# A change to a kernel

A Trainium2 kernel in raw Bass. Each change is traced through the code before it is run; then its result is given, and at the end why.

## The inputs

From the reference program:

~~~python
kernel_name = 'mk_gnn_preln_d1_gnn_r8_da88e5'
~~~

The reference program's inputs, by name, type and shape:

~~~text
x: float32 [12500, 128]
src: int32 [412500]
dst: int32 [412500]
edge_attr_64: float32 [412500, 64]
L0_gnn_Wn: float32 [128, 128]
L0_gnn_bn: float32 [128]
L0_gnn_Wq: float32 [128, 128]
L0_gnn_bq: float32 [128]
L0_gnn_Wk: float32 [128, 128]
L0_gnn_bk: float32 [128]
L0_gnn_Wv: float32 [128, 128]
L0_gnn_bv: float32 [128]
L0_gnn_We: float32 [64, 128]
L0_gnn_be: float32 [128]
L0_gnn_A1: float32 [384, 128]
L0_gnn_b1: float32 [128]
L0_gnn_A2: float32 [128, 8]
L0_gnn_b2: float32 [8]
L0_gnn_gamma: float32 [128]
L0_gnn_beta: float32 [128]
~~~

## The kernel

This version passes the check below. Parts that the changes do not touch are left out, as marked.

~~~python
from collections import namedtuple
from contextlib import ExitStack
import concourse.bass as bass
from concourse import mybir
P = 128
PER = 8
GE = P * PER
UNROLL = 4
COPIES = 4
HALF = PER // 2
WIN = 64
EPS = 1e-5
SLOPE = 0.2
UNIT = 4
# ... lines 15 to 33 left out
RING = 8
BITS = 3
BATCH = 4
# ... lines 37 to 60 left out
def known(s):
    return isinstance(s, int)
def at_least(s, n):
    return (not known(s)) or s >= n
def count(s, u, unit, ahead=0):
    g, v = s + ahead, (u + ahead) % UNROLL
    if known(s):
        return unit * (g // UNROLL + 1)
    return (g - v) * (unit // UNROLL) + unit
def gnn_layer(nc, x, src, dst, edge, Wn, bn, Wq, bq, Wk, bk, Wv, bv, We, be, A1, b1, A2, b2,
# ... lines 71 to 89 left out
    NU = NT * PASSES
# ... lines 91 to 107 left out
    with ExitStack() as ctx:
        def sb(name, shape, dt=F32):
            return ctx.enter_context(nc.sbuf_tensor(name, shape, dt))
        def sem(name):
            return ctx.enter_context(nc.semaphore(name))
        passed = sem("passed")
        eps = sb("eps", [P, 1])
        ident = sb("ident", [P, P])
        ident_b = sb("ident_b", [P, P], BF16)
# ... lines 117 to 145 left out
        with ExitStack() as st:
            def tmp(name, shape, dt=F32):
                return st.enter_context(nc.sbuf_tensor(name, shape, dt))
            def psum(name, shape):
                return st.enter_context(nc.psum_tensor(name, shape, F32))
# ... lines 151 to 217 left out
            def tiles(s):
                return 2 if known(s) and s == NSTEP else NB
            def upto_last(s):
                return (not known(s)) or 0 <= s <= NSTEP
            def node_steps(eng, step):
                run_steps(eng, -3, UNROLL + 1, LOOP_END, NSTEP, step)
            with nc.Block() as block:
                @block.gpsimd
                def _(pool):
                    nc.gpsimd.memset(dgroup[:, CH - 1, :], 0).then_inc(made, 1)
                    nc.gpsimd.memset(eps[:], EPS).then_inc(made, 1)
                    nc.gpsimd.memset(ident[:], 0.0).then_inc(made, 1)
# ... lines 230 to 241 left out
                    nc.gpsimd.affine_select(out=ident[:], in_=ident[:], compare_op=ALU.not_equal, fill=1.0,
# ... lines 243 to 251 left out
                    edge_of = same_edge[:].rearrange("p (r c) -> p r c", r=BATCH)
                    nc.gpsimd.affine_select(out=edge_of, in_=edge_of, compare_op=ALU.is_ge, fill=0.0,
                                            base=0, pattern=[[-H, BATCH], [-COLS, UNIT]], channel_multiplier=1).then_inc(made, 1)
                    pool.wait_ge(made, N_FILLED + 6)
                    nc.gpsimd.affine_select(out=edge_of, in_=edge_of, compare_op=ALU.is_ge, fill=0.0,
                                            base=H - 1, pattern=[[H, BATCH], [COLS, UNIT]], channel_multiplier=-1).then_inc(made, 1)
# ... lines 258 to 281 left out
                def _(sp):
                    row = lambda v: v.rearrange("(a d) -> a d", a=1).to_broadcast([P, v.shape[0]])
# ... lines 284 to 311 left out
                    for c in range(UNIT):
                        for m in range(BATCH):
# ... lines 314 to 319 left out
                    def step(s, u):
                        if known(s) and s == 0:
# ... lines 322 to 325 left out
                        if known(s) and s < 0:
# ... lines 327 to 334 left out
                    sp.wait_ge(b2_in, 16 * UNIT * BATCH)
# ... lines 336 to 338 left out
                def _(pe):
                    pe.wait_ge(made, N_MADE)
                    pe.wait_ge(w_in, 16 * FIRST_LOADS)
                    pe.transpose(ps_w[:, 0, 0:P], wq[:], ident[:])
                    pe.transpose(ps_w[:, 0, P:2 * P], wk[:], ident[:])
                    pe.transpose(ps_w[:, 0, 2 * P:2 * P + DE], we[:], ident[0:DE, 0:DE]).then_inc(w_turned, 1)
# ... lines 345 to 349 left out
                    pe.matmul(ps_w[:, 0, 0:P], bcol[:, 0:1].to_broadcast([P, P]), a1[:, 0, :], start=True, stop=True)
                    pe.matmul(ps_w[:, 0, P:2 * P], bcol[:, 1:2].to_broadcast([P, P]), a1[:, 1, :], start=True, stop=False)
                    pe.matmul(ps_w[:, 0, P:2 * P], bcol[:, 2:3].to_broadcast([P, P]), a1[:, 2, :], start=False,
                              stop=True).then_inc(w_made, 1)
                    def turn(s, u):
                        pe.wait_ge(xn_ready, s + 1)
                        if at_least(s, 2):
                            pe.wait_ge(hT_ready, s - 1)
                        for k in range(tiles(s)):
                            last = pe.transpose(ps_t[:, u % 2, k * P:(k + 1) * P], xn[:, u % 2, k, :], ident[:])
                        last.then_inc(turned, 1)
                    def project(s, u):
                        pe.wait_ge(hT_ready, s + 1)
                        if known(s) and s == 0:
# ... lines 364 to 371 left out
                    def step(s, u):
                        if upto_last(s + 1):
                            turn(s + 1, u + 1)
# ... lines 375 to 378 left out
                    for c in range(CH):
                        pe.matmul(ps_w[:, 0, c * P:(c + 1) * P], dmin[:, c:c + 1].to_broadcast([P, P]), ident[:],
                                  start=True, stop=True)
                        last = pe.matmul(ps_w[:, 1, c * P:(c + 1) * P], dspan[:, c:c + 1].to_broadcast([P, P]), ident[:],
# ... lines 383 to 385 left out
                def _(act):
# ... lines 387 to 407 left out
                    def copy_last(s, u):
# ... lines 409 to 411 left out
                        nc.scalar.activation(raw[:, u % 2, :], ps_m[:, NB - 1, :], ACT.Copy).then_inc(raw_ready, 1)
# ... lines 413 to 423 left out
                def _(dve):
                    def stats_of(s, u):
                        dve.wait_ge(x_in[u], count(s, u, 32) + (16 if u == 0 else 0))
# ... lines 427 to 458 left out
                    def constants():
# ... lines 460 to 466 left out
                        nc.vector.tensor_copy(ident_b[:], ident[:]).then_inc(ready, 1)
                        nc.vector.tensor_copy(before_b[:], tri_f[:]).then_inc(ready, 1)
                    def weights_of():
# ... lines 470 to 480 left out
                        for m in range(BATCH):
# ... lines 482 to 491 left out
                    def step(s, u):
                        if known(s) and LOOP_END < s <= LOOP_END + 2 * CH:
# ... lines 494 to 496 left out
                        if known(s) and s == -1:
# ... lines 498 to 500 left out
                        if known(s) and s == -2:
# ... lines 502 to 516 left out
        def group_edges(s):
            return TAIL0 if known(s) and s == LAST else s * GE
        def in_group(s, n):
            return (not known(s)) or 0 <= s + n < NG
# ... lines 521 to 523 left out
        def looped(eng, lo, hi, step):
            assert lo % UNROLL == 0 and (hi - lo) % UNROLL == 0
            with eng.Fori(0, (hi - lo) // UNROLL) as i:
# ... lines 527 to 529 left out
        def group_steps(eng, step):
            one_by_one(0, UNROLL, step)
            looped(eng, UNROLL, LOOPS_END, step)
            one_by_one(LOOPS_END, NG, step)
        INSIDE = DONE * NT
        def has_unit(o, i, k):
            return (not known(i)) or 0 <= i * o.units + k < o.u_total
        def past_unit(o, i, k):
            return (not known(i)) or i * o.units + k >= 0
# ... lines 539 to 542 left out
        def units_left(o, i):
            return o.units if not known(i) else min(o.units, o.u_total - i * o.units)
        def batch_size(o, i, k):
            return min(BATCH, units_left(o, i) - k // BATCH * BATCH)
        def ended(o, i, k):
            if not past_unit(o, i, k):
                return None
            i, k = unit_of(o, i, k)
            return (i, k) if k % BATCH == batch_size(o, i, k) - 1 else None
# ... lines 552 to 554 left out
        def spread_count(o, i, k):
            g = i * o.units + k
            if o.inside:
                return g + 1
# ... lines 559 to 577 stand in the diff
                sp.sem_inc(passed, 1)
            h, row = place_of(p, b)
            sp.dma_start(o.u_rows[:, r, :, :],
                         slots_tab[h][bass.ds(row, UNIT * P), :].rearrange("(c p) f -> p c f", p=P)[:, :, D:D + U0]).then_inc(o.u_in[r], 16)
            sp.dma_start(o.q_bits[:, r, :], qb_tab[bass.ds(b * P, P), :]).then_inc(o.u_in[r], 16)
        def spread_lo(pe, o, i, k):
            g, n, r = i * o.units + k, o.ps_lo.shape[1], o.lo_b.shape[1]
            pe.wait_ge(o.lo_ready, g + 1)
# ... lines 586 to 594 stand in the diff
            r, one = o.u_rows.shape[1], o.onehot.shape[1]
            pe.wait_ge(o.u_in[k % r], in_count(o, i, k))
            if past_unit(o, i, k - n):
                pe.wait_ge(o.mid_ready, g - (n - 1))
            for c in range(UNIT):
                pe.matmul(o.ps_z[:, k % n, c, :], o.u_rows[:, k % r, c, 1:U0], ident[:], is_transpose=True,
                          start=(c == 0), stop=False, skip_group_check=True)
            pe.wait_ge(o.one_ready, g + 1)
            for m in range(BITS):
# ... lines 604 to 611 stand in the diff
            pe.wait_ge(o.mid_ready, g + 1)
            if m == 0 and past_unit(o, i, k - 1):
                pe.wait_ge(o.raised_ready, batch_at(o, i, k))
            if k == 1 and o.ps_sum is o.ps_s and past_unit(o, i, -o.units):
                pe.wait_ge(o.scored, i)
# ... lines 617 to 624 stand in the diff
            at, w = first * UNIT, batch_size(o, i, k) * UNIT
            own = o.ps_sum is not o.ps_s
            pe.wait_ge(o.kept_ready, batch_at(o, i, k) + 1)
# ... lines 628 to 635 stand in the diff
            act.wait_ge(o.s_ready, heads_count(o, i, k))
            if past_unit(o, i, first - 1):
                act.wait_ge(o.kept_ready, batch_at(o, i, k))
            nc.scalar.activation(o.raised[:], o.ps_s[:, 0:P], ACT.Identity, bias=b2_at[:, 0:1]).then_inc(o.raised_ready, 1)
        def keep_heads(dve, o, i, k):
            first = k // BATCH * BATCH
            dve.wait_ge(o.raised_ready, batch_at(o, i, k) + 1)
            if past_unit(o, i, first - 1):
                dve.wait_ge(o.sum_made, sum_count(o, i, first - 1))
            nc.vector.scalar_tensor_tensor(o.kept[:], o.raised[:], SLOPE, o.raised[:], ALU.mult, ALU.max).then_inc(o.kept_ready, 1)
        def take_scores(dve, o, i):
            w = units_left(o, i) * UNIT
            at = bass.ds(i * (o.units * UNIT) + o.first * UNIT, w)
            dve.wait_ge(o.sum_made, sum_count(o, i, units_left(o, i) - 1))
            if o.inside:
                nc.vector.tensor_copy(score[:, at], o.ps_sum[:, P:P + w]).then_inc(o.scored, 1)
            else:
                dve.wait_ge(mask_chain, 2)
                nc.vector.tensor_tensor(score[:, at], o.ps_sum[:, P:P + w], weight[:, at], ALU.add).then_inc(o.scored, 1)
        def scale_z(act, o, i, k):
            g, n = i * o.units + k, o.low.shape[1]
            act.wait_ge(o.z_ready, z_count(o, i, k))
            if past_unit(o, i, k - n):
                act.wait_ge(o.mid_ready, g - (n - 1))
            nc.scalar.activation(o.low[:, k % n, :, :], o.ps_z[:, k % o.ps_z.shape[1], :, :], ACT.Copy, scale=SLOPE
                                 ).then_inc(o.low_ready, 1)
        def local_ids(dve, o, i, k):
            r, n = o.u_rows.shape[1], o.lo_b.shape[1]
            dve.wait_ge(o.u_in[k % r], in_count(o, i, k))
            if past_unit(o, i, k - n):
                dve.wait_ge(o.lo_spread, spread_count(o, i, k - n))
            nc.vector.tensor_copy(o.lo_b[:, k % n, :], o.u_rows[:, k % r, :, 0]).then_inc(o.lo_ready, 1)
# ... lines 668 to 673 stand in the diff
                                    ).then_inc(o.one_ready, 1)
        def leaky_z(dve, o, i, k):
            g, n = i * o.units + k, o.mid.shape[1]
            dve.wait_ge(o.low_ready, g + 1)
            if past_unit(o, i, k - n):
                dve.wait_ge(o.s_ready, heads_count(o, i, k - n))
            nc.vector.tensor_tensor(o.mid[:, k % n, :, :], o.low[:, k % o.low.shape[1], :, :], o.ps_z[:, k % o.ps_z.shape[1], :, :], ALU.max
                                    ).then_inc(o.mid_ready, 1)
        with ExitStack() as st:
            def tmp(name, shape, dt=F32):
                return st.enter_context(nc.sbuf_tensor(name, shape, dt))
            def psum(name, shape):
                return st.enter_context(nc.psum_tensor(name, shape, F32))
# ... lines 687 to 692 left out
            edges = tmp("edges", [P, UNROLL, PER, P])
            mixed = tmp("mixed", [P, 2, PER, P])
            hot = tmp("hot", [P, 2, PER, NBK], BF16)
            twos = tmp("twos", [P, 2, HALF, NBK], BF16)
# ... lines 697 to 699 left out
            slot_f = tmp("slot_f", [P, UNROLL, PER])
            slot_i = tmp("slot_i", [P, UNROLL, PER], I32)
# ... lines 702 to 722 stand in the diff
            emptied = [sem("emptied0"), sem("emptied1")]
            early_seen = sem("early_seen")
            edges_in = [sem(f"edges_in{u}") for u in range(UNROLL)]
            win_in = [sem(f"win_in{u}") for u in range(UNROLL)]
# ... lines 727 to 738 stand in the diff
            alike_ready = sem("alike_ready")
# ... lines 740 to 746 stand in the diff
            pass_seen = sem("pass_seen")
            ok_chain = sem("ok_chain")
# ... lines 749 to 759 left out
            LAST_BODY = bodies(o) - 1
            END = units_left(o, LAST_BODY) - 1
            HELD_UP = [START + UNROLL * ((NT // 2 * p - AHEAD) // UNROLL) for p in range(DONE)]
            CHECKED = [p for p in range(DONE) if p != MASKED]
            AT_CUT = (CUT - 1 - START) // UNROLL
            EIGHT = 2 * UNROLL
# ... lines 766 to 771 stand in the diff
                return o.q_bits[:, 2 * u:2 * u + 2, m * D:(m + 1) * D]
            def split_here(s, late):
                return (not known(s)) or 0 <= s - PREP - late < NQ
            def steady(eng, first, end, step):
                with eng.Fori(first, end) as i:
                    for j in range(UNROLL):
                        step(i * UNROLL + (START + j), j, [(i, 2 * j), (i, 2 * j + 1)])
            def quick(eng, step):
                with eng.Fori(0, FAST) as i:
# ... lines 781 to 786 left out
            def last_body(step):
                for j in range(3):
                    step(LOOPS_END + j, j, [(LAST_BODY, 2 * j), (LAST_BODY, 2 * j + 1)])
            def both_steps(eng, step):
                one_body(0, step)
                steady(eng, 1, STEADY, step)
                quick(eng, step)
                last_body(step)
            with nc.Block() as block:
                @block.sync
                def _(sp):
# ... lines 798 to 810 left out
                        sp.dma_start(slots_tab[h][bass.ds(b * CAPS[h] + FILLED[h] * P, TAILS[h] * P), :].rearrange("(p c) f -> p c f", p=P),
                                     no_row[:, 0:TAILS[h], :]).then_inc(emptied[h], 16)
# ... lines 813 to 825 stand in the diff
                    def load(s, u):
                        if in_group(s, 0):
# ... lines 828 to 839 left out
                    def load_prep(s, u):
# ... lines 841 to 843 left out
                            empty(s * 2 - 2 * PREP, 0)
                            empty(s * 2 - (2 * PREP - 1), 0)
# ... lines 846 to 852 stand in the diff
                            sp.wait_ge(scattered[u], 16 * PER * ((seen + UNROLL - 1 - u) // UNROLL))
                    def load_both(t, u, n, p, g, r, b):
                        load(t, u)
                        for e in range(2):
                            unit(g + e, (r + e) % RING, b + e, p)
# ... lines 858 to 875 left out
                    def load_fast(t, u, g, r, n):
                        load(t, u)
                        for e in range(n):
                            unit(g + e, (r + e) % RING, g + e - (DONE - 1) * NT, DONE - 1)
                    def load_quick():
                        g0, p = STEADY * BODY, DONE - 1
                        for j in range(EIGHT):
                            t = QUICK + j
                            load(t, j % UNROLL)
                            for g in range(g0 + 3 * j, g0 + 3 * j + 3):
                                if g == p * NT:
                                    wait_pass(p)
                                unit(g, g % RING, g % NT, g // NT)
# ... lines 889 to 891 left out
                        for j in range(3):
                            g = LAST_BODY * BODY + 2 * j
# ... lines 894 to 924 left out
                def _(pool):
                    def scatter(s, u, h):
                        pool.wait_ge(slot_ready, s + 1)
                        pool.wait_ge(lo_done, s + 1)
                        for k in range(0, HALF, 2):
                            pool.wait_ge(row_done, s * HALF + (k + 2))
# ... lines 931 to 935 left out
                    with pool.If(flag):
# ... lines 937 to 944 left out
                        one_by_one(LOOPS_END, NG, lambda s, u: scatter(s, u, 1))
                        for u in range(UNROLL):
# ... lines 947 to 961 stand in the diff
                            pe.wait_ge(based, s)
                        for j in range(HALF):
                            pe.matmul(ps_rank[:, 0:NBK], before_b[:], twos[:, u % 2, j, :], start=(j == 0), stop=False,
                                      skip_group_check=True)
# ... lines 966 to 972 stand in the diff
                        if k % 2 == 0:
                            pe.wait_ge(feats_ready, s * 2 + (k // 2 + 1))
                        if k >= 2 or at_least(s, 1):
# ... lines 976 to 1008 stand in the diff
                            heads(pe, o, *unit_of(o, i, k - 1))
                        if has_unit(o, i, k + 1):
# ... lines 1011 to 1053 stand in the diff
                                act.wait_ge(scattered[u], count(s, u, 16 * PER, -UNROLL))
# ... lines 1055 to 1061 stand in the diff
                    def middle_bits(n, u):
                        act.wait_ge(q_rest, n + 1)
                        nc.scalar.activation(bits_of(u, 1), staged(u), ACT.Copy).then_inc(q_mid, 1)
                    def top_bits(n, u):
                        act.wait_ge(q_in[u], count(n, u, 16))
                        if at_least(n, UNROLL):
# ... lines 1068 to 1080 stand in the diff
                        if split_here(s, 1):
                            middle_bits(s - (PREP + 1), (u - 1) % UNROLL)
                        if split_here(s, 0):
# ... lines 1084 to 1111 stand in the diff
                        one_by_one(PREP, PREP + UNROLL, prep_step)
                        looped(act, PREP + UNROLL, 60, prep_step)
# ... lines 1114 to 1116 left out
                        raise_heads(act, o, LAST_BODY, END)
                @block.vector
                def _(dve):
                    def indices(c):
# ... lines 1121 to 1123 left out
                        first = base_neg[:, g0:g1].rearrange("p (g k) -> p g k", k=1).to_broadcast([P, n, PER])
# ... lines 1125 to 1135 left out
                        if c == NSEG - 1:
                            nc.vector.tensor_tensor(bkt_all[:, LAST, :], bkt_all[:, LAST, :], dump[:], ALU.max
                                                    ).then_inc(index_chain, 1)
# ... lines 1139 to 1145 stand in the diff
                                                ALU.is_equal).then_inc(onehot_ready, 1)
                    def buckets(s):
# ... lines 1148 to 1154 stand in the diff
                                                ALU.is_equal).then_inc(hot_ready, 1)
                        dve.wait_ge(hot_ready, s + 1)
                        nc.vector.tensor_tensor(twos[:, u % 2, :, :], hot[:, u % 2, 0:HALF, :], hot[:, u % 2, HALF:PER, :], ALU.add
                                                ).then_inc(twos_ready, 1)
                    def compare(s):
                        nc.vector.tensor_tensor(alike[:], buckets(s).rearrange("p (j o) -> p j o", o=1).to_broadcast([P, PER, PER]),
                                                buckets(s).rearrange("p (o j) -> p o j", o=1).to_broadcast([P, PER, PER]),
                                                ALU.is_equal).then_inc(alike_ready, 1)
                    def last_free(s):
                        if at_least(s, 1):
                            dve.wait_ge(slot_ready, s)
# ... lines 1166 to 1172 stand in the diff
                        dve.wait_ge(alike_ready, s + 1)
                        nc.vector.tensor_tensor(held[:, :, NBK:NBK + PER], alike[:], lower[:], ALU.mult).then_inc(held_ready, 1)
                        dve.wait_ge(full_ready, s + 1)
                        nc.vector.tensor_tensor(base[:], base[:], ps_rank[:, NBK:2 * NBK], ALU.add).then_inc(based, 1)
                        nc.vector.tensor_tensor(held[:, :, 0:NBK], full_p.rearrange("p (a b) -> p a b", a=1).to_broadcast([P, PER, NBK]),
# ... lines 1178 to 1180 left out
                    def slots(s, u, early, h):
                        if at_least(s, UNROLL):
                            dve.wait_ge(scattered[u], count(s, u, 16 * PER, -UNROLL))
# ... lines 1184 to 1245 left out
                    def unit(i, k):
                        if has_unit(o, i, k + 1):
                            one_of(dve, o, *unit_of(o, i, k + 1))
                        leaky_z(dve, o, i, k)
                        if ended(o, i, k - 1):
                            keep_heads(dve, o, *ended(o, i, k - 1))
                        if k == 1 and past_unit(o, i, -o.units):
                            take_scores(dve, o, i - 1)
                        if has_unit(o, i, k + 2):
                            local_ids(dve, o, *unit_of(o, i, k + 2))
                    def both(s, u, units, h):
                        if in_group(s, 2):
                            one_hot(s + 2, (u + 2) % UNROLL)
                        unit(*units[0])
                        if in_group(s, 2):
                            bucket(s + 2, (u + 2) % UNROLL)
                        for n in units[1:]:
                            unit(*n)
                        if known(s) and s + 1 == CUT:
                            begin_piece(1)
                        if in_group(s, 1):
# ... lines 1267 to 1274 left out
                    with dve.If(flag):
# ... lines 1276 to 1320 left out
                        keep_heads(dve, o, LAST_BODY, END)
                        take_scores(dve, o, LAST_BODY)
# ... lines 1323 to 1341 left out
        def branches(eng, with_slots, with_gather):
            flag = eng.value_load(ok_i[0:1, 0:1], min_val=0, max_val=1)
            with eng.If(flag):
                with_slots()
            with eng.Else():
                with_gather()
        LEFT = -(-(NU - INSIDE) // LEFT_BODY)
        def score_steps(eng, step):
            for k in range(o.units):
                step(0, k)
            with eng.Fori(1, LEFT - 2) as i:
# ... lines 1353 to 1360 left out
        def unit_steps(eng, step):
# ... lines 1362 to 1365 left out
            with eng.Fori(1, FULL_PAIRS) as i:
# ... lines 1367 to 1369 left out
            with eng.Fori(FULL_PAIRS + 1, NT // 2 - 1) as i:
# ... lines 1371 to 1374 left out
        def has(i, k):
            return (not known(i)) or 0 <= i * PAIR + k < NU
        def past(i, k):
            return (not known(i)) or i * PAIR + k >= 0
# ... lines 1379 to 1384 left out
        with ExitStack() as st:
            def tmp(name, shape, dt=F32):
                return st.enter_context(nc.sbuf_tensor(name, shape, dt))
            def psum(name, shape):
                return st.enter_context(nc.psum_tensor(name, shape, F32))
            weight = tmp("weight", [P, NU * UNIT])
            inside = tmp("inside", [P, NU * UNIT])
            minus = inside
# ... lines 1393 to 1414 left out
            with ExitStack() as ps1:
# ... lines 1416 to 1418 left out
                o = Scores(inside=False, units=LEFT_BODY, first=INSIDE, u_total=NU - INSIDE,
                           u_rows=tmp("u_rows", [P, LEFT_RING, UNIT, U0]), q_bits=tmp("q_bits", [P, LEFT_RING, BITS * D], BF16),
                           lo_b=tmp("lo_b", [P, 3, UNIT], BF16), onehot=tmp("onehot", [P, 3, UNIT, P], BF16),
                           low=tmp("low", [P, 3, UNIT, P]), mid=tmp("mid", [P, LEFT_RING, UNIT, P]),
                           raised=tmp("raised", [P, P]), kept=tmp("kept", [P, P]),
                           ps_lo=psum1("ps_lo", [P, 3, UNIT, P]), ps_z=psum1("ps_z", [P, 3, UNIT, P]), ps_s=psum1("ps_s", [P, 512]),
                           ps_sum=psum1("ps_sum", [P, 512]), u_in=[sem(f"u_in{r}") for r in range(2 * UNROLL)],
                           lo_ready=sem("lo_ready"), lo_spread=stepped, one_ready=sem("one_ready"), z_ready=stepped,
                           low_ready=sem("low_ready"), mid_ready=sem("mid_ready"), s_ready=stepped,
                           raised_ready=sem("raised_ready"), kept_ready=sem("kept_ready"), sum_made=stepped, scored=sem("scored"))
# ... lines 1429 to 1449 left out
        with ExitStack() as st:
            def tmp(name, shape, dt=F32):
                return st.enter_context(nc.sbuf_tensor(name, shape, dt))
            def psum(name, shape):
                return st.enter_context(nc.psum_tensor(name, shape, F32))
# ... lines 1455 to 1464 left out
            with ExitStack() as s1:
# ... lines 1466 to 1469 left out
                edgeT = tmp1("edgeT", [P, 2, HALF, P])
# ... lines 1471 to 1499 left out
            with ExitStack() as ps2:
                sp_z = ps2.enter_context(nc.psum_tensor("sp_z", [P, 2, PER, P], F32))
                sp_e = ps2.enter_context(nc.psum_tensor("sp_e", [P, HALF, P], F32))
# ... lines 1503 to 1533 left out
        with nc.Block() as block:
            @block.sync
            def _(sp):
# ... lines 1537 to 1574 left out
                def load1(s, u):
                    e0 = group_edges(s)
                    if at_least(s, UNROLL):
                        sp.wait_ge(sl_turned, s - (UNROLL - 1))
                        sp.wait_ge(g_in[u], count(s, u, 32 * PER, -UNROLL))
# ... lines 1580 to 1583 left out
                def load2(s, u):
                    e0 = group_edges(s)
                    if at_least(s, UNROLL):
                        sp.wait_ge(src_float, s - (UNROLL - 1))
                        sp.wait_ge(kv_in[u], count(s, u, 16 * PER, -UNROLL))
# ... lines 1589 to 1611 left out
            def _(pool):
# ... lines 1613 to 1627 left out
                def gather1(s, u):
                    pool.wait_ge(s_in[u], count(s, u, 48))
# ... lines 1630 to 1638 left out
                def gather2(s, u):
                    pool.wait_ge(i_in[u], count(s, u, 32))
# ... lines 1641 to 1646 left out
                def scatter2(s, u):
                    pool.wait_ge(row_chain, s * 3 + 3)
                    for j in range(PER):
                        if j % HALF == 0:
                            pool.wait_ge(x_copied, s * 2 + (j // HALF + 1))
# ... lines 1652 to 1684 left out
            def _(pe):
# ... lines 1686 to 1713 left out
                def with_slots():
# ... lines 1715 to 1717 left out
                    make_z(pe, o, 0, 0).then_inc(stepped, 1)
# ... lines 1719 to 1721 left out
                    sum_heads(pe, o, LEFT - 2, o.units - 1).then_inc(stepped, 2)
                    heads_of(LEFT - 1, end).then_inc(stepped, 1)
                    sum_heads(pe, o, LEFT - 1, end).then_inc(stepped, 3)
                    unit_steps(pe, sum_step)
                def turn1(s, u):
                    pe.wait_ge(s_in[u], count(s, u, 48))
# ... lines 1728 to 1732 left out
                def z1(s, u):
                    pe.wait_ge(sl_edgeT, s + 1)
                    pe.wait_ge(g_in[u], count(s, u, 32 * PER))
# ... lines 1736 to 1790 left out
            def _(act):
# ... lines 1792 to 1858 left out
                def copy_edges(s, u):
# ... lines 1860 to 1862 left out
                    nc.scalar.activation(edgeT[:, u % 2, :, :], sp_e[:], ACT.Copy).then_inc(sl_edgeT, 1)
# ... lines 1864 to 1875 left out
                def prepare2(s, u):
                    act.wait_ge(i_in[u], count(s, u, 32))
# ... lines 1878 to 1881 left out
                    nc.scalar.activation(src_f[:, u, :], src_i[:, u, :], ACT.Copy).then_inc(src_float, 1)
                    nc.scalar.activation(w_now[:, u, :], sl_weight[:, bass.ds(s * PER, PER)], ACT.Copy).then_inc(w_ready, 1)
                def weigh2(s, u):
                    act.wait_ge(w_ready, s + 1)
                    act.wait_ge(kv_in[u], count(s, u, 16 * PER))
# ... lines 1887 to 1892 left out
                def copy_sums(s, u):
                    for b in range(2):
# ... lines 1895 to 1898 left out
                        nc.scalar.activation(summed[:, u, h0:h1, :], sp_x[:, h0:h1, :], ACT.Copy).then_inc(x_copied, 1)
# ... lines 1900 to 1925 left out
            def _(dve):
# ... lines 1927 to 1961 left out
                def find_last_top():
                    dve.wait_ge(o.scored, bodies(o))
# ... lines 1964 to 2139 left out
~~~

## The check

Each version is built for the chip and then run in the instruction-level simulator with its race detector on. The run must end, and the outputs must be finite and agree with the reference within bounds. A version can fail by a data race, a semaphore race, a deadlock, NaN or inf, wrong values, a read of memory that it has not written, or a refusal by the build. The simulator fills memory that was never written with NaN and refuses most reads of bytes that still belong to an earlier tile.

## Change 1, to the kernel above

~~~diff
--- before.py
+++ after.py
@@ -559,19 +559,17 @@
             return 1 if known(i) and g < 3 else g
         def heads_count(o, i, k):
             if o.inside:
-                return i * o.units + k + 1
+                return i * o.units + k + 3
             i, k = unit_of(o, i, k)
             return i * o.units + k // BATCH * BATCH + (batch_size(o, i, k) + 4)
         def z_count(o, i, k):
-            return i * o.units + k + (1 if o.inside else 2)
+            return i * o.units + k + 2
         def batch_at(o, i, k):
             i, k = unit_of(o, i, k)
             return i * (o.units // BATCH) + k // BATCH
         def sum_count(o, i, k):
-            if o.inside:
-                return batch_at(o, i, k) + 1
             i, k = unit_of(o, i, k)
-            return i * o.units + k // BATCH * BATCH + (batch_size(o, i, k) + 7)
+            return i * o.units + k // BATCH * BATCH + (batch_size(o, i, k) + (3 if o.inside else 7))
         def load_unit(sp, o, r, b, p, freed):
             if freed is not None:
                 sp.wait_ge(o.z_ready, freed)
@@ -586,9 +584,8 @@
             if past_unit(o, i, k - n):
                 pe.wait_ge(o.one_ready, g - (n - 1))
             for c in range(UNIT):
-                last = pe.matmul(o.ps_lo[:, k % n, c, :], o.lo_b[:, k % r, c:c + 1].to_broadcast([P, P]), ident_b[:], start=True, stop=True)
-            if o.inside:
-                last.then_inc(o.lo_spread, 1)
+                last = pe.matmul(o.ps_lo[:, k % n, c, :], o.lo_b[:, k % r, c:c + 1].to_broadcast([P, P]), ident_b[:],
+                                 is_transpose=o.inside, start=True, stop=True)
             return last
         def make_z(pe, o, i, k):
             g, n = i * o.units + k, o.ps_z.shape[1]
@@ -604,8 +601,6 @@
                 last = pe.matmul(o.ps_z[:, k % n, :, :].rearrange("p c e -> p (c e)"), o.q_bits[:, k % r, m * D:(m + 1) * D],
                                  o.onehot[:, k % one, :, :].rearrange("p c e -> p (c e)"), start=False,
                                  stop=(m == BITS - 1), skip_group_check=True)
-            if o.inside:
-                last.then_inc(o.z_ready, 1)
             return last
         def heads(pe, o, i, k):
             g, n, m = i * o.units + k, o.mid.shape[1], k % BATCH
@@ -617,8 +612,6 @@
             for c in range(UNIT):
                 last = pe.matmul(o.ps_s[c * COLS:(c + 1) * COLS, 0:P], a2_at[:, m, :], o.mid[:, k % n, c, :],
                                  start=(m == 0), stop=(m == batch_size(o, i, k) - 1), skip_group_check=True)
-            if o.inside:
-                last.then_inc(o.s_ready, 1)
             return last
         def sum_heads(pe, o, i, k):
             first = k // BATCH * BATCH
@@ -628,8 +621,6 @@
             if own and first == 0 and past_unit(o, i, -o.units):
                 pe.wait_ge(o.scored, i)
             last = pe.matmul(o.ps_sum[:, P + at:P + at + w], o.kept[:], same_edge[:, 0:w], start=own, stop=True, skip_group_check=True)
-            if o.inside:
-                last.then_inc(o.sum_made, 1)
             return last
         def raise_heads(act, o, i, k):
             first = k // BATCH * BATCH
@@ -668,6 +659,8 @@
         def one_of(dve, o, i, k):
             n = o.onehot.shape[1]
             dve.wait_ge(o.lo_spread, spread_count(o, i, k))
+            if o.inside and past_unit(o, i, k - 2) and ended(o, i, k - 2):
+                dve.wait_ge(o.raised_ready, batch_at(o, *ended(o, i, k - 2)) + 1)
             if past_unit(o, i, k - n):
                 dve.wait_ge(o.z_ready, z_count(o, i, k - n))
             nc.vector.tensor_scalar(o.onehot[:, k % n, :, :], o.ps_lo[:, k % o.ps_lo.shape[1], :, :], part[:, 0:1], None, ALU.is_equal
@@ -702,21 +695,23 @@
             rows = tmp("rows", [P, UNROLL, PER, RW])
             limit = tmp("limit", [P, PER])
             least = tmp("least", [P, 6])
-            ps_e = psum("ps_e", [P, HALF, P])
+            ps_e = psum("ps_e", [P, 2, HALF, P])
             ps_row = psum("ps_row", [P, 2, 2, 2 * D])
             ps_rank = psum("ps_rank", [P, 512])
             ps_dve = psum("ps_dve", [P, 512])
-            ps_s0 = psum("ps_s0", [P, 512])
+            ps_ls = psum("ps_ls", [P, 512])
+            unit_made = sem("unit_made")
             o = Scores(inside=True, units=BODY, first=0, u_total=INSIDE,
                        u_rows=tmp("u_rows0", [P, RING, UNIT, U0]), q_bits=tmp("q_bits0", [P, RING, BITS * D], BF16),
                        lo_b=tmp("lo_b0", [P, 4, UNIT], BF16), onehot=tmp("onehot0", [P, 4, UNIT, P], BF16),
                        low=tmp("low0", [P, 1, UNIT, P]), mid=tmp("mid0", [P, 1, UNIT, P]),
                        raised=tmp("raised0", [P, P]), kept=tmp("kept0", [P, P]),
-                       ps_lo=psum("ps_lo0", [P, 1, UNIT, P]), ps_z=psum("ps_z0", [P, 1, UNIT, P]), ps_s=ps_s0, ps_sum=ps_s0,
+                       ps_lo=ps_ls[:, 0:2 * P].bitcast(BF16).rearrange("p (a c e) -> p a c e", a=1, c=UNIT),
+                       ps_z=psum("ps_z0", [P, 1, UNIT, P]), ps_s=ps_ls[:, 2 * P:], ps_sum=ps_ls[:, 2 * P:],
                        u_in=[sem(f"u_in0_{r}") for r in range(RING)],
-                       lo_ready=sem("lo_ready0"), lo_spread=sem("lo_spread0"), one_ready=sem("one_ready0"), z_ready=sem("z_ready0"),
-                       low_ready=sem("low_ready0"), mid_ready=sem("mid_ready0"), s_ready=sem("s_ready0"),
-                       raised_ready=sem("raised_ready0"), kept_ready=sem("kept_ready0"), sum_made=sem("sum_made0"), scored=sem("scored0"))
+                       lo_ready=sem("lo_ready0"), lo_spread=unit_made, one_ready=sem("one_ready0"), z_ready=unit_made,
+                       low_ready=sem("low_ready0"), mid_ready=sem("mid_ready0"), s_ready=unit_made,
+                       raised_ready=sem("raised_ready0"), kept_ready=sem("kept_ready0"), sum_made=unit_made, scored=sem("scored0"))
             iota_p = ps_dve[:, 0:NBK]
             full_p = ps_dve[:, NBK:2 * NBK]
             index_in = sem("index_in")
@@ -727,12 +722,11 @@
             padded = sem("padded")
             iota_there = sem("iota_there")
             index_chain = sem("index_chain")
-            half_turned = sem("half_turned")
+            begun = sem("begun")
             feats_ready = sem("feats_ready")
             onehot_ready = sem("onehot_ready")
             hot_ready = sem("hot_ready")
             twos_ready = sem("twos_ready")
-            rank_made = sem("rank_made")
             full_ready = sem("full_ready")
             based = sem("based")
             held_ready = sem("held_ready")
@@ -740,7 +734,7 @@
             slot_chain = sem("slot_chain")
             slot_ready = sem("slot_ready")
             limit_ready = sem("limit_ready")
-            row_made = sem("row_made")
+            rows_made = sem("rows_made")
             row_done = sem("row_done")
             lo_done = sem("lo_done")
             base_set = sem("base_set")
@@ -766,6 +760,16 @@
             FAST = (LOOPS_END - QUICK) // EIGHT
             assert START % UNROLL == 0 and (LOOPS_END - QUICK) % EIGHT == 0 and NG - LOOPS_END == 3
             assert STEADY * BODY + 3 * EIGHT * FAST + 6 == INSIDE and NT // 2 * (DONE - 1) + START == QUICK + 2
+            def wait_turned(eng, s):
+                if known(s) and s == 0:
+                    eng.wait_ge(begun, 1)
+                else:
+                    eng.wait_ge(rows_made, s * 2 - 1)
+            def wait_ranked(eng, s):
+                if known(s) and s == 0:
+                    eng.wait_ge(begun, 1)
+                else:
+                    eng.wait_ge(rows_made, s * 2)
             def staged(u):
                 return o.u_rows[:, u, :, :].rearrange("p c f -> p (c f)")[:, 0:2 * D].rearrange("p (t f) -> p t f", t=2)
             def bits_of(u, m):
@@ -813,13 +817,13 @@
                     def load_edges(s, u):
                         e0 = group_edges(s)
                         if at_least(s, UNROLL):
-                            sp.wait_ge(half_turned, s * 2 - 2 * (UNROLL - 1))
+                            wait_turned(sp, s - UNROLL)
                             sp.sem_inc(passed, 1)
                         sp.dma_start(edges[:, u, :, 0:DE], edge[bass.ds(e0, GE), :].rearrange("(p j) f -> p j f", p=P)
                                      ).then_inc(edges_in[u], 16)
                     def load_window(s, u):
                         if at_least(s, UNROLL):
-                            sp.wait_ge(row_made, s * HALF - (UNROLL - 1) * HALF)
+                            sp.wait_ge(rows_made, s * 2 - 2 * (UNROLL - 1))
                         sp.sem_inc(passed, 1)
                         row = sp.value_load(base_i[0:1, bass.ds(s, 1)], min_val=0, max_val=N - WIN)
                         sp.dma_start(win[DE:P, u, :], kv_tab[bass.ds(row, WIN), :]).then_inc(win_in[u], 16)
@@ -846,7 +850,7 @@
                         if split_here(s, 5):
                             store_q(s - (PREP + 5), (u - 1) % UNROLL)
                     def unit(g, r, b, p):
-                        load_unit(sp, o, r, b, p, None if known(g) and g < RING else g - (RING - 1))
+                        load_unit(sp, o, r, b, p, None if known(g) and g < RING else g - (RING - 2))
                     def wait_pass(p):
                         seen = CUT if p == MASKED else HELD_UP[p] + 1
                         for u in range(UNROLL):
@@ -947,15 +951,14 @@
                             pool.wait_ge(scattered[u], 16 * PER * ((NG + UNROLL - 1 - u) // UNROLL))
                 @block.tensor
                 def _(pe):
-                    def turn_half(s, u, b):
-                        if b == 0:
-                            pe.wait_ge(edges_in[u], count(s, u, 16))
-                            pe.wait_ge(onehot_ready, s + 1)
-                        if b or at_least(s, 1):
-                            pe.wait_ge(feats_ready, s * 2 + b)
-                        for k in range(HALF):
-                            last = pe.transpose(ps_e[:, k, :], edges[:, u, HALF * b + k, :], ident[:])
-                        last.then_inc(half_turned, 1)
+                    def turn(s, u):
+                        pe.wait_ge(edges_in[u], count(s, u, 16))
+                        pe.wait_ge(onehot_ready, s + 1)
+                        if at_least(s, 1):
+                            pe.wait_ge(feats_ready, s * 2)
+                        for k in range(PER):
+                            last = pe.transpose(ps_e[:, k // HALF, k % HALF, :], edges[:, u, k, :], ident[:])
+                        return last
                     def rank(s, u):
                         pe.wait_ge(twos_ready, s + 1)
                         if at_least(s, 1):
@@ -966,7 +969,7 @@
                         for j in range(HALF):
                             last = pe.matmul(ps_rank[:, NBK:2 * NBK], ones_b[:], twos[:, u % 2, j, :], start=False,
                                              stop=(j == HALF - 1), skip_group_check=True)
-                        last.then_inc(rank_made, 1)
+                        return last
                     def make_rows(s, u, k):
                         if k == 0:
                             pe.wait_ge(win_in[u], count(s, u, 16))
@@ -976,33 +979,28 @@
                             pe.wait_ge(row_done, s * HALF + (k - 1))
                         for j in (2 * k, 2 * k + 1):
                             last = pe.matmul(ps_row[:, k % 2, j % 2, :], mixed[:, u % 2, j, :], win[:, u, :], start=True, stop=True)
-                        last.then_inc(row_made, 1)
+                        if k % 2:
+                            last.then_inc(rows_made, 1)
                     def step(s, u):
-                        more = in_group(s, 1)
-                        if more:
-                            turn_half(s + 1, (u + 1) % UNROLL, 0)
+                        turn(s + 1, (u + 1) % UNROLL)
                         make_rows(s, u, 0)
                         make_rows(s, u, 1)
-                        if more:
-                            turn_half(s + 1, (u + 1) % UNROLL, 1)
+                        rank(s + 1, (u + 1) % UNROLL)
                         make_rows(s, u, 2)
-                        if more:
-                            rank(s + 1, (u + 1) % UNROLL)
                         make_rows(s, u, 3)
                     def keep_warm():
                         for k in range(HALF):
                             pe.matmul(o.ps_z[:, 0, k, :], ident[:], ident[:], start=True, stop=True)
                     def warm_step(s, u):
-                        turn_half(s + 1, (u + 1) % UNROLL, 0)
+                        turn(s + 1, (u + 1) % UNROLL)
                         make_rows(s, u, 0)
                         make_rows(s, u, 1)
                         keep_warm()
-                        turn_half(s + 1, (u + 1) % UNROLL, 1)
                         keep_warm()
+                        rank(s + 1, (u + 1) % UNROLL)
                         make_rows(s, u, 2)
-                        rank(s + 1, (u + 1) % UNROLL)
+                        make_rows(s, u, 3)
                         keep_warm()
-                        make_rows(s, u, 3)
                         keep_warm()
                     def unit(i, k):
                         if past_unit(o, i, k - 1):
@@ -1011,43 +1009,39 @@
                             spread_lo(pe, o, *unit_of(o, i, k + 1))
                         if ended(o, i, k - 2):
                             sum_heads(pe, o, *ended(o, i, k - 2))
-                        make_z(pe, o, i, k)
+                        make_z(pe, o, i, k).then_inc(unit_made, 1)
                     def both(s, u, units):
                         v, more, late = (u + 1) % UNROLL, in_group(s, 1), len(units) // 2
                         if more:
-                            turn_half(s + 1, v, 0)
+                            turn(s + 1, v)
                         make_rows(s, u, 0)
-                        unit(*units[0])
                         make_rows(s, u, 1)
-                        for n in units[1:late]:
-                            unit(*n)
-                        if more:
-                            turn_half(s + 1, v, 1)
-                        make_rows(s, u, 2)
-                        for n in units[late:]:
+                        for n in units[:late]:
                             unit(*n)
                         if more:
                             rank(s + 1, v)
+                        make_rows(s, u, 2)
                         make_rows(s, u, 3)
+                        for n in units[late:]:
+                            unit(*n)
                     flag = pe.value_load(local_i[0:1, 0:1], min_val=0, max_val=1)
                     with pe.If(flag):
-                        turn_half(0, 0, 0)
-                        turn_half(0, 0, 1)
-                        rank(0, 0)
+                        turn(0, 0)
+                        rank(0, 0).then_inc(begun, 1)
                         one_by_one(0, UNROLL, step)
                         looped(pe, UNROLL, START - UNROLL, warm_step)
                         one_by_one(START - UNROLL, START, step)
-                        spread_lo(pe, o, 0, 0)
+                        spread_lo(pe, o, 0, 0).then_inc(unit_made, 1)
                         both_steps(pe, both)
-                        heads(pe, o, LAST_BODY, END)
-                        sum_heads(pe, o, LAST_BODY, END)
+                        heads(pe, o, LAST_BODY, END).then_inc(unit_made, 1)
+                        sum_heads(pe, o, LAST_BODY, END).then_inc(unit_made, 1)
                 @block.scalar
                 def _(act):
-                    def copy_feats(s, u, b):
-                        if b == 0 and at_least(s, 2):
-                            act.wait_ge(row_made, s * HALF - HALF)
-                        act.wait_ge(half_turned, s * 2 + (b + 1))
-                        nc.scalar.activation(mixed[:, u % 2, HALF * b:HALF * (b + 1), :], ps_e[:], ACT.Copy).then_inc(feats_ready, 1)
+                    def copy_feats(s, u):
+                        wait_turned(act, s)
+                        for b in range(2):
+                            nc.scalar.activation(mixed[:, u % 2, HALF * b:HALF * (b + 1), :], ps_e[:, b, :, :], ACT.Copy
+                                                 ).then_inc(feats_ready, 1)
                     def copy_rows(s, u, k):
                         if k == 0:
                             if at_least(s, UNROLL):
@@ -1055,7 +1049,7 @@
                             act.wait_ge(hot_ready, s + 1)
                             nc.scalar.activation(rows[:, u, :, D], lo_all[:, bass.ds(s, 1), :].rearrange("p a j -> p (a j)"),
                                                  ACT.Copy).then_inc(lo_done, 1)
-                        act.wait_ge(row_made, s * HALF + (k + 1))
+                        act.wait_ge(rows_made, s * 2 + (k // 2 + 1))
                         nc.scalar.activation(
                             rows[:, u, 2 * k:2 * k + 2, 0:2 * U0].rearrange("p j (a c) -> p j a c", a=2)[:, :, :, 0:D],
                             ps_row[:, k % 2, :, :].rearrange("p j (a c) -> p j a c", a=2), ACT.Copy).then_inc(row_done, 1)
@@ -1068,13 +1062,9 @@
                             act.wait_ge(q_out[u], count(n, u, 16, -UNROLL))
                         nc.scalar.activation(bits_of(u, 0), staged(u), ACT.Copy).then_inc(q_top, 1)
                     def step(s, u):
-                        more = in_group(s, 1)
-                        if more:
-                            copy_feats(s + 1, (u + 1) % UNROLL, 0)
                         copy_rows(s, u, 0)
                         copy_rows(s, u, 1)
-                        if more:
-                            copy_feats(s + 1, (u + 1) % UNROLL, 1)
+                        copy_feats(s + 1, (u + 1) % UNROLL)
                         copy_rows(s, u, 2)
                         copy_rows(s, u, 3)
                     def prep_step(s, u):
@@ -1084,28 +1074,24 @@
                             top_bits(s - PREP, u)
                         step(s, u)
                     def unit(i, k):
+                        scale_z(act, o, i, k)
                         if ended(o, i, k - 1):
                             raise_heads(act, o, *ended(o, i, k - 1))
-                        scale_z(act, o, i, k)
                     def both(s, u, units):
-                        v, more, late = (u + 1) % UNROLL, in_group(s, 1), len(units) // 2
-                        if more:
-                            copy_feats(s + 1, v, 0)
+                        late = len(units) // 2
                         copy_rows(s, u, 0)
-                        unit(*units[0])
                         copy_rows(s, u, 1)
-                        for n in units[1:late]:
+                        for n in units[:late]:
                             unit(*n)
-                        if more:
-                            copy_feats(s + 1, v, 1)
+                        if in_group(s, 1):
+                            copy_feats(s + 1, (u + 1) % UNROLL)
                         copy_rows(s, u, 2)
+                        copy_rows(s, u, 3)
                         for n in units[late:]:
                             unit(*n)
-                        copy_rows(s, u, 3)
                     flag = act.value_load(local_i[0:1, 0:1], min_val=0, max_val=1)
                     with act.If(flag):
-                        copy_feats(0, 0, 0)
-                        copy_feats(0, 0, 1)
+                        copy_feats(0, 0)
                         act.wait_ge(padded, 1)
                         one_by_one(0, UNROLL, step)
                         looped(act, UNROLL, PREP, step)
@@ -1139,7 +1125,7 @@
                             dve.wait_ge(index_chain, 4 * c + 5)
                     def one_hot(s, u):
                         if at_least(s, UNROLL):
-                            dve.wait_ge(half_turned, s * 2 - 2 * (UNROLL - 1))
+                            wait_turned(dve, s - UNROLL)
                         nc.vector.tensor_tensor(edges[:, u, :, DE:P],
                                                 iota_p[:, 0:WIN].rearrange("p (a b) -> p a b", a=1).to_broadcast([P, PER, WIN]),
                                                 rel_all[:, bass.ds(s, 1), :].rearrange("p a (j o) -> p (a j) o", o=1).to_broadcast([P, PER, WIN]),
@@ -1148,7 +1134,7 @@
                         return bkt_all[:, bass.ds(s, 1), :].rearrange("p a j -> p (a j)")
                     def bucket(s, u):
                         if at_least(s, 2):
-                            dve.wait_ge(rank_made, s - 1)
+                            wait_ranked(dve, s - 2)
                         nc.vector.tensor_tensor(hot[:, u % 2, :, :],
                                                 iota_p.rearrange("p (a b) -> p a b", a=1).to_broadcast([P, PER, NBK]),
                                                 buckets(s).rearrange("p (j o) -> p j o", o=1).to_broadcast([P, PER, NBK]),
@@ -1166,7 +1152,7 @@
                         nc.vector.tensor_scalar(limit[:], buckets(s), float(CAPS[0]), float(FILLED[0] * P - 1), ALU.mult, ALU.add
                                                 ).then_inc(limit_ready, 1)
                     def pick(s, u):
-                        dve.wait_ge(rank_made, s + 1)
+                        wait_ranked(dve, s)
                         if at_least(s, 1):
                             dve.wait_ge(based, s)
                         nc.vector.tensor_tensor(full_p, ps_rank[:, 0:NBK], base[:], ALU.add).then_inc(full_ready, 1)
~~~

### Trace

1. Hunks in order.
- Counts: inside `heads_count` becomes g+3, `z_count` g+2, `sum_count` first+size+3, with g = i·units+k.
- `spread_lo`: matmul gains `is_transpose=o.inside`; its inc goes, as do those in `make_z`, `heads`, `sum_heads`.
- `one_of`: new wait on `raised_ready`.
- PSUM: `ps_e` doubles; `ps_lo` (bf16 view) and `ps_s`/`ps_sum` share `ps_ls`; four semaphores alias `unit_made`.
- `half_turned`, `rank_made`, `row_made` give way to `begun`, `rows_made`; helpers `wait_turned`, `wait_ranked`.
- SP: waits in `load_edges`, `load_window`; `freed` = g-(RING-2).
- PE: `turn` does 8 transposes, steps reordered, incs moved to the callers.
- ACT: `copy_feats` copies both halves, its `row_made` wait goes; `scale_z` now precedes `raise_heads`.
- DVE: `one_hot`, `bucket`, `pick` use the helpers.

2. PSUM space. `ps_e` 4 KiB = 2 banks; `ps_row` 2·2·256·4 = 4 KiB (D = 128, from `ps_z` 128 wide per chunk) = 2; `ps_rank`, `ps_dve`, `ps_ls`, `ps_z0` one each. Total 8, the same as before (1+2+1+1+1+1+1). `ps_lo` is 256 fp32 = 512 bf16 = 4×128; `ps_sum[:, P+at:P+at+w]` lies in 256 columns if BODY·UNIT ≤ 128; `steady` gives 8 units per body, so 32 columns. It fits.

3. The bf16 transpose. Input `lo_b` bf16, `ident_b` bf16, output bf16, each run 128 elements at unit step on a 4-byte boundary. The Trainium skill (PSUM — Partial Sum Buffer) states that a transpose writes the input dtype, that aligned even runs land correctly, and that a 2-byte transpose clears the bank's written-bits whatever its flag. The operand is legal; the bit clearing needs step 4.

4. Does the clearing break the `heads` accumulation in `ps_ls`? PE `unit(i, k)` issues heads(k-1), then `spread_lo`(k+1) into `ps_ls`, then `sum_heads` if k-2 ended a batch, then `make_z`(k). `heads` has `start=(m == 0)` and runs m = 0..3 over four units.
- unit 1: heads(0), start=True, four quadrants c·COLS; bits set on columns 256..383. Then spread_lo(2): 128 partitions, clears all bits of the bank.
- unit 2: heads(1), start=False, bits clear, so it overwrites instead of adding.
- units 3 and 4: the same for heads(2), heads(3).
After the batch `ps_s[:, 0:P]` holds only m = 3's product. `a2_at[:, m, :]` spans all COLS output partitions, and `same_edge` selects partitions c·COLS + r·H.. for r in BATCH, so each m owns H rows and the group depends on adding. Rows of m = 0..2 are lost. Formerly `ps_lo0` had its own bank. This gives finite wrong scores on every schedule, seen only when outputs are compared, so any race would be reported earlier.

5. `unit_made` values. spread_lo(0) gives 1; `make_z`(g) gives g+2; the final `heads` and `sum_heads` give U+2, U+3 (U = INSIDE). The Trainium skill (TensorE: Matmul & The Clock Gate) states matmuls complete in program order, so a later inc covers earlier matmuls.
- `z_count` g+2: exact.
- `spread_count` g+1: spread(g) is issued in unit g-1, whose make_z gives g+1. Exact; g = 0 gives 1.
- `heads_count` g+3: heads(g) is in unit g+1, inc g+3. Last: g = U-1 gives U+2, the final `heads`.
- `sum_count`: batch end e = first+size-1, sum in unit e+2, inc e+4 = first+size+3. Last batch: e = U-1 gives U+3, met by the final `sum_heads`.
- SP `freed` g-6 = z_count(g-8). Matches RING 8.

6. Cycles among units. DVE unit(k): one_of(k+1) needs `unit_made` ≥ k+2, make_z(k), which needs one_ready k+1 (previous DVE unit) and mid_ready k. leaky_z(k) needs scale_z(k), needing k+2, and heads_count(k-1) = k+2. For batch end e = 3: raise_heads(3) in ACT unit 4 needs 6 = make_z(4). one_of(5) in DVE unit 4 waits `raised_ready` 1, from that raise, which follows scale_z(4); scale_z(4) needs mid_ready 4 from DVE unit 3. keep_heads(3) follows in DVE unit 4, and PE unit 5 waits raised then kept. No cycle.

7. Bank `ps_ls` across engines. PE writes in unit k: heads(k-1), after `mid_ready` ≥ k, which DVE posts after one_of(k) in its own order; spread_lo(k+1) waits `one_ready` ≥ k+1. DVE one_of(k+1) reads after make_z(k), and heads(k) in unit k+1 waits mid_ready k+1, posted by leaky_z(k) after one_of(k+1). ACT raise(3) reads after `unit_made` 6; PE unit 5 begins with heads(4), m = 0, waiting `raised_ready` ≥ 1; the DVE read one_of(5) is held by the new wait. take_scores(i-1) at k = 1: e = -1 relative, sum in PE unit 1, inc make_z(1); the next PE write is heads(k=1) in unit 2, which waits `scored` ≥ i. Ordered.

8. `rows_made`. Step s incs after make_rows 1 (2s+1) and 3 (2s+2). turn(s+1) precedes the first, so turn(s) is done at 2s-1; rank(s+1) precedes the second, so rank(s) at 2s. `load_window` waits 2s-6 = 2(s-4)+2, the end of step s-4. `copy_rows` k waits 2s+k//2+1. The helpers match; s = 0 uses `begun` after rank(0).

9. `ps_row` slots. make_rows k waits `row_done` ≥ 4s+k-1, copy k-2 done; k = 0, 1 need only the previous step's copies, and k = 2, 3 need copies 0, 1, available after 2s+1. ACT reading bank 1 (copy 1) beside PE writing bank 0 (k = 2) is a different bank.

10. Removed `row_made` wait in `copy_feats`. It overwrites `mixed[(s)%2]`, last read by make_rows(s-2); `wait_turned(s)` = 2s-1 > 2(s-2)+2 = 2s-2. Covered. `turn(s)` waits `feats_ready` ≥ 2s, both copies of s-1, before rewriting `ps_e`.

11. Cross-step cycles. PE step s: make_rows(s,0) needs feats(s), copied mid ACT step s-1, after its early units; ACT early units need PE early units of that step. DVE `both(s)`: one_hot(s+2) waits turned(s-2), bucket(s+2) waits ranked(s) = 2s, from PE step s-1. pick(s+1) comes after the DVE units and waits 2s+2; PE reaches that after rank(s+1), needing `based` ≥ s+1 from pick(s) in DVE step s-1, and after early units only. PE late units need DVE units of step s, which precede pick(s+1). PE early unit 0 of step s+1 needs DVE units of step s only; unit 1 needs DVE unit 0 of step s+1, behind pick(s+1), reachable. The rest of the DVE and SP schedules is left out. In the printed lines no cycle appears.

12. Weighing. Space, counts, bank ordering and waits close. The certain fault is step 4: each bf16 transpose into `ps_ls` clears the bits between the `start=False` matmuls of `heads`, and the simulator follows written-bits. A race in omitted lines or a build refusal of the bf16 view would come first, but no printed line shows one. Forecast: finite wrong scores.

Verdict before the run: it gives wrong values (chance of passing: 36 in 100).

### Result

The version failed with a data race.

~~~text
PsumBankConflict: PSUM bank conflict (core 0): PE WRITE(ps_ls) and the earlier DVE READ(ps_ls) both use PSUM bank 6, partitions 0-31, and nothing orders them: the earlier instruction is DVE instruction #1507 and engine PE is only synchronized with DVE instructions through #1506.
Prior Instruction I-14897 : DVE TensorCopy out=[dt.float32@score_set:R[DVE_tmp_14902][[3528, 128], [1, 32]]] in=[dt.float32@ps_ls_set+384:[[512, 128], [1, 32]]]  update:S[scored0]++1
Current Instruction I-9865 :  PE Matmult wait:S[mid_ready0]>=R[PE_tmp_9756] out=[dt.float32@ps_ls_set+256:[[512, 32], [1, 128]]] in=[dt.float32@mid0_set:[[512, 128], [1, 128]], dt.float32@a2_at_set+32:[[128, 128], [1, 32]]] start_tensor_calc=False stop_tensor_calc=False tile_size=(128, 32) tile_position=(0, 0) 
  Fil
~~~

## Trying a fix

DVE #1507 is the `take_scores` copy of 32 columns at `ps_ls`+384; the PE line is `heads` with m = 1 (`a2_at`+32) at +256. Its wait for `scored` hangs on `o.ps_sum is o.ps_s`. The change passes two separate slices `ps_ls[:, 2 * P:]`, so the test is false: `heads` loses the wait, and `own` puts it before `sum_heads`, which comes later. Step 7 assumed the wait. One shared object must be passed for both. That leaves step 4's fault: `spread_lo` clears the bank's bits between `start=False` matmuls. The scores need a bank without `ps_lo`. `ps_dve` appears only as `iota_p` and `full_p`, likely DVE data, so SBUF can hold it; two fewer `onehot0` slots pay its 2 KiB. The message's end is cut.

~~~diff
--- before.py
+++ after.py
@@ -699,14 +699,15 @@
             ps_row = psum("ps_row", [P, 2, 2, 2 * D])
             ps_rank = psum("ps_rank", [P, 512])
-            ps_dve = psum("ps_dve", [P, 512])
+            ps_dve = tmp("ps_dve", [P, 512])
             ps_ls = psum("ps_ls", [P, 512])
+            ps_s0 = psum("ps_s0", [P, 512])
             unit_made = sem("unit_made")
             o = Scores(inside=True, units=BODY, first=0, u_total=INSIDE,
                        u_rows=tmp("u_rows0", [P, RING, UNIT, U0]), q_bits=tmp("q_bits0", [P, RING, BITS * D], BF16),
-                       lo_b=tmp("lo_b0", [P, 4, UNIT], BF16), onehot=tmp("onehot0", [P, 4, UNIT, P], BF16),
+                       lo_b=tmp("lo_b0", [P, 4, UNIT], BF16), onehot=tmp("onehot0", [P, 2, UNIT, P], BF16),
                        low=tmp("low0", [P, 1, UNIT, P]), mid=tmp("mid0", [P, 1, UNIT, P]),
                        raised=tmp("raised0", [P, P]), kept=tmp("kept0", [P, P]),
                        ps_lo=ps_ls[:, 0:2 * P].bitcast(BF16).rearrange("p (a c e) -> p a c e", a=1, c=UNIT),
-                       ps_z=psum("ps_z0", [P, 1, UNIT, P]), ps_s=ps_ls[:, 2 * P:], ps_sum=ps_ls[:, 2 * P:],
+                       ps_z=psum("ps_z0", [P, 1, UNIT, P]), ps_s=ps_s0, ps_sum=ps_s0,
                        u_in=[sem(f"u_in0_{r}") for r in range(RING)],
                        lo_ready=sem("lo_ready0"), lo_spread=unit_made, one_ready=sem("one_ready0"), z_ready=unit_made,
~~~

`ps_s0` is one object, so the identity test holds and `heads` waits for `scored` again; its bank sees no `spread_lo`, so the sums survive. PSUM stays at 8 banks. `onehot0` gives back 2 KiB and `ps_dve` takes 2 KiB. With two slots, `one_of`(k+1) already waits for `make_z`(k), so the slot is free. The main risks are a left-out line in which PE writes `iota_p`, and a fault hidden in the reordered steps. A pass is somewhat more likely than not. Chance of passing: 64 in 100.

The patched version passed the check.

The pass confirms `scored` is waited for again through one `ps_s0`, which cures the race; the patched version was not run on a chip. It gives up the scores' share of `ps_ls` and leaves `one_of`'s `raised_ready` wait as surplus order for the banks. That `iota_p` and `full_p` could leave PSUM was a guess, because the lines that fill and use them are partly left out.

## Why change 1 failed

The deciding rule is in the Trainium skill (PSUM — Partial Sum Buffer): two engines must not use one bank and quadrant at once, even at disjoint columns. A chip would be harmed when the two overlap, with a collision error and wrong reads. Before the change, `ps_s=ps_s0, ps_sum=ps_s0` passed one object, so the wait for `scored` stood in `heads`. The wait in `sum_heads` comes three units later.

The trace in hindsight. Step 7 went wrong: "the next PE write is heads(k=1) in unit 2, which waits `scored` ≥ i." It found the right pair but assumed the wait was emitted. Step 12 repeats the error in "bank ordering and waits close" and in "no printed line shows one". No step noticed that `own` also flips, giving `sum_heads` `start=True` inside an open `heads` group (effect not run); in the patched version `own` is false again.

Step 4's reading of a chip rests on the PSUM page of the Trainium skill, which says that a 2-byte transpose clears the bank's bits. Its forecast of "finite wrong scores" in this check is not borne out: the run stopped at the race, and the patched version takes the scores out of that bank, so no printed result tests the claim. The counts in steps 2, 5 and 8 recount correctly.

To carry over. When a change rewrites the arguments that build a shared record of buffers, re-evaluate every `is` or `is not` test on those fields, since two equal slices are different objects and a guarded wait or `start` flag can flip. Before closing any ordering step on a wait that stands under a condition, confirm that the condition is true in the new version.
